# A change to a kernel

A Trainium2 kernel in raw Bass for eight cores. Each change is traced through the code before it is run; then its result is given, and at the end why.

## The inputs

From the reference program:

~~~python
kernel_name = 'mk_adj_resnorm_d1_adj_r2_ba96ea'
_drawn_inputs = setup_inputs
def setup_inputs(seed: int=0):
    np.random.seed(seed)
    _w = jnp.asarray
    def _rec_inputs():
        import jax
        import jax.numpy as jnp
        _gk = jax.random.key(seed)
        x = 7.22e-05 + 1 * jax.random.normal(jax.random.fold_in(_gk, 1), (128, 64, 512), jnp.float32)
        _a = jax.random.bernoulli(jax.random.fold_in(_gk, 2), 0.0625, (64, 64))
        _a = jnp.logical_or(_a, jnp.eye(64, dtype=bool))
        _af = _a.astype(jnp.float32)
        adj = _af
        return (x, adj)
    x, adj = _rec_inputs()
    def _L0_gnn_setup():
        import jax, jax.numpy as jnp
        import numpy as np
        EPS = 1e-08
        def _row_stochastic_causal(A, causal_mask):
            A = A * causal_mask
            deg = jnp.maximum(A.sum(axis=-1, keepdims=True), EPS)
            return A / deg
        key = jax.random.key(seed)
        k = jax.random.split(key, 5)
        B, N, D = (4, 1024, 512)
        s = 1.0 / np.sqrt(D)
        h = jax.random.normal(k[0], (B, N, D), dtype=jnp.float32)
        W_lang = jax.random.normal(k[1], (D, D), dtype=jnp.float32) * s
        W_grav = jax.random.normal(k[2], (D, D), dtype=jnp.float32) * s
        W_V = jax.random.normal(k[3], (D, D), dtype=jnp.float32) * s
        W_O = jax.random.normal(k[4], (D, D), dtype=jnp.float32) * s
        causal_mask = jnp.tril(jnp.ones((N, N), dtype=jnp.float32))
        gate_logit = jnp.zeros((), jnp.float32)
        log_sigma = jnp.zeros((), jnp.float32)
        return {'h': h, 'causal_mask': causal_mask, 'W_lang': W_lang, 'W_grav': W_grav, 'W_V': W_V, 'W_O': W_O, 'gate_logit': gate_logit, 'log_sigma': log_sigma}
    _L0_gnn_all = _L0_gnn_setup()
    _L0_gnn_in = {k: v for k, v in _L0_gnn_all.items() if k in ('W_lang', 'W_grav', 'W_V', 'W_O', 'gate_logit', 'log_sigma')}
    del _L0_gnn_all
    return {'x': x, 'adj': adj, 'L0_gnn_W_lang': _L0_gnn_in['W_lang'], 'L0_gnn_W_grav': _L0_gnn_in['W_grav'], 'L0_gnn_W_V': _L0_gnn_in['W_V'], 'L0_gnn_W_O': _L0_gnn_in['W_O'], 'L0_gnn_gate_logit': _L0_gnn_in['gate_logit'], 'L0_gnn_log_sigma': _L0_gnn_in['log_sigma']}
def setup_inputs(seed=0):
    import zlib
    import numpy as np
    out = dict(_drawn_inputs(seed))
    spreads = {}
    factors = {}
    for name, (base, spread) in spreads.items():
        noise = np.random.default_rng([zlib.crc32(name.encode()), seed]).standard_normal(out[name].shape)
        drawn = base * np.exp(spread * noise) if base else spread * noise
        out[name] = jnp.asarray(drawn.astype(out[name].dtype))
    for name, factor in factors.items():
        out[name] = (out[name] * factor).astype(out[name].dtype)
    return out
~~~

## The kernel

This version passes the check below.

~~~python
from contextlib import ExitStack
import numpy as np
import concourse.bass as bass
from concourse import mybir
from concourse.alu_op_type import AluOpType as ALU
ACT = mybir.ActivationFunctionType
F32 = mybir.dt.float32
F32R = mybir.dt.float32r
AX_X = mybir.AxisListType.X
NCORES = 8
P = 128
EPS_DEG = 1e-8
EPS_LN = 1e-5
LANG, GRAV, VAL, OUT = range(4)
def adj_resnorm(nc, x, xT, wT_lang, wT_grav, w_v, wT_o, adj, gate_logit, log_sigma, out):
    GRAPHS, N, D = x.shape
    DC = D // P
    TILES = 4
    ROWS = TILES * P
    GROUPS = GRAPHS * N // ROWS
    HALF = D // 2
    LATE = GROUPS * TILES - 2
    HALVES = (slice(0, HALF), slice(HALF, D))
    RING = 4
    assert P == 2 * N and ROWS == D == 512 and GROUPS == 2 and DC == TILES
    order = [("z", g, w, j) for g in range(GROUPS) for w in (LANG, GRAV) for j in range(DC)]
    order += [("c", i) for i in range(DC)]
    order += [("v", 0, 0), ("v", 0, 1), ("out", 0, 0), ("v", 0, 2), ("out", 0, 1), ("v", 0, 3), ("out", 0, 2),
              ("v", 1, 0), ("out", 0, 3), ("v", 1, 1), ("out", 1, 0), ("v", 1, 2), ("out", 1, 1),
              ("v", 1, 3, 0), ("out", 1, 2), ("v", 1, 3, 1), ("out", 1, 3, 0), ("out", 1, 3, 1)]
    LAST = (1, TILES - 1)
    JOB = {name: i for i, name in enumerate(order)}
    HI_COUNT = {name: i + 1 for i, name in enumerate([n for n in order if n[0] != "out"])}
    x_rows = x.rearrange("(g t a) n d -> g t (a n) d", t=TILES, a=2)
    out_rows = out.rearrange("(g t a) n d -> g t (a n) d", t=TILES, a=2)
    with ExitStack() as ctx:
        def sb(name, shape, dt=F32):
            return ctx.enter_context(nc.sbuf_tensor(name, shape, dt))
        def ps(name, shape):
            return ctx.enter_context(nc.psum_tensor(name, shape, F32))
        def sem(name):
            return ctx.enter_context(nc.semaphore(name))
        ring = [ps(f"ring{i}", [P, D]) for i in range(RING)]
        gram = ps("gram", [P, TILES, 2, P])
        cross_T = ps("cross_T", [P, TILES, P])
        aux = ps("aux", [P, TILES * P])
        kT_ps = aux[:, :].rearrange("p (t n) -> p t n", n=P)
        spread_ps = aux[:, :].rearrange("p (t w m) -> p t w m", w=2, m=N)
        SPARE = {("z", 0, GRAV, 0): aux[:, :], ("z", 0, GRAV, 1): cross_T[:, :, :].rearrange("p t n -> p (t n)")}
        assert all(RING <= JOB[name] < RING + len(SPARE) for name in SPARE)
        stage = [sb(f"stage{i}", [P, DC, D]) for i in range(4)]
        W_SLOT, XT_SLOT, ROWS_SLOT = (0, 2, 0, 1), (1, 3), (2, 3)
        rows = [stage[s] for s in ROWS_SLOT]
        w_hi = [sb(f"w_hi{i}", [P, DC, D], F32R) for i in range(4)]
        w_lo = [sb(f"w_lo{i}", [P, DC, D], F32R) for i in range(4)]
        hT_hi = [sb(f"hT_hi{i}", [P, DC, ROWS], F32R) for i in range(GROUPS)]
        hT_lo = [sb(f"hT_lo{i}", [P, DC, ROWS], F32R) for i in range(GROUPS)]
        zT = [sb(f"zT{i}", [P, DC, 2, ROWS], F32R) for i in range(2)]
        c_hi, c_lo = w_hi[LANG], w_lo[LANG]
        v_hi, v_lo = w_hi[GRAV], w_lo[GRAV]
        zeros = sb("zeros", [P, 2 * P], F32R)
        ident = sb("ident", [P, P])
        ident_r = sb("ident_r", [P, P], F32R)
        ident_own = sb("ident_own", [P, N])
        adj_own = sb("adj_own", [P, N])
        not_eye = sb("not_eye", [P, N])
        mask = sb("mask", [P, N])
        same_graph = sb("same_graph", [P, P], F32R)
        scal = sb("scal", [P, 9])
        exponent_scale = sb("exponent_scale", [P, TILES])
        w_pair = sb("w_pair", [P, TILES, 2])
        minus_half = sb("minus_half", [P, TILES])
        plus_half = sb("plus_half", [P, TILES])
        ln_eps = sb("ln_eps", [P, 1])
        table_probe = sb("table_probe", [P, 1])
        cross = sb("cross", [P, TILES, 2, N], F32R)
        half_sym = sb("half_sym", [P, TILES, 2, N])
        sym = sb("sym", [P, TILES, 2, N])
        diag = sb("diag", [P, TILES, 2, N])
        lang0 = sb("lang0", [P, TILES, N])
        dist = sb("dist", [P, TILES, N])
        expd = sb("expd", [P, TILES, N])
        att = sb("att", [P, TILES, 2, N])
        att_s = sb("att_s", [P, TILES, 2, N])
        norm2 = sb("norm2", [P, TILES, 2])
        cols = sb("cols", [P, TILES, 2])
        cols_r = sb("cols_r", [P, 2, TILES, 2], F32R)
        cols_d = sb("cols_d", [P, 2, TILES, 2, N], F32R)
        clamped = sb("clamped", [P, TILES])
        exp_bias = sb("exp_bias", [P, TILES])
        rowsum = sb("rowsum", [P, TILES, 2])
        norm = sb("norm", [P, TILES])
        least_sum = sb("least_sum", [P, TILES, 2])
        deg = sb("deg", [P, TILES, 2])
        deg_r = sb("deg_r", [P, TILES, 2])
        factor = sb("factor", [P, TILES, 2])
        k_own = sb("k_own", [P, TILES, N])
        k_split = sb("k_split", [P, TILES, 2, N], F32R)
        kT_hi = sb("kT_hi", [P, TILES, P], F32R)
        kT_lo = sb("kT_lo", [P, TILES, P], F32R)
        stats = sb("stats", [P, GROUPS * TILES, 2, 6])
        moments = sb("moments", [P, GROUPS * TILES, 2])
        var_eps = sb("var_eps", [P, GROUPS * TILES])
        minus_mean = sb("minus_mean", [P, GROUPS * TILES])
        rstd = sb("rstd", [P, GROUPS * TILES])
        shift = sb("shift", [P, GROUPS * TILES])
        stage_loaded = [[sem(f"stage_loaded{i}_{c}") for c in range(DC)] for i in range(4)]
        first_loaded = [sem(f"first_loaded{h}") for h in range(2)]
        first_hi_ready = sem("first_hi_ready")
        rows_loaded = [sem(f"rows_loaded{g}") for g in range(GROUPS)]
        small_loaded = sem("small_loaded")
        out_stored = sem("out_stored")
        w_hi_ready = [sem(f"w_hi_ready{i}") for i in range(4)]
        w_lo_ready = [sem(f"w_lo_ready{i}") for i in range(4)]
        h_hi_ready = [sem(f"h_hi_ready{g}") for g in range(GROUPS)]
        h_lo_ready = [sem(f"h_lo_ready{g}") for g in range(GROUPS)]
        zeros_ready = sem("zeros_ready")
        consts = sem("consts")
        table_ready = sem("table_ready")
        own_ready = sem("own_ready")
        mask_ready = sem("mask_ready")
        scalars = sem("scalars")
        sigma_exp = sem("sigma_exp")
        ring_filled = sem("ring_filled")
        hi_written = sem("hi_written")
        ring_drained = sem("ring_drained")
        gram_filled = sem("gram_filled")
        cross_copied = sem("cross_copied")
        gram_read = sem("gram_read")
        cross_transposed = sem("cross_transposed")
        sym_ready = sem("sym_ready")
        lang0_ready = sem("lang0_ready")
        diag_ready = sem("diag_ready")
        cols_r_ready = sem("cols_r_ready")
        cols_d_ready = sem("cols_d_ready")
        clamp_ready = sem("clamp_ready")
        cols_ready = sem("cols_ready")
        norm_ready = sem("norm_ready")
        spread_filled = sem("spread_filled")
        lang_ready = sem("lang_ready")
        dist_ready = sem("dist_ready")
        exp_ready = sem("exp_ready")
        grav_ready = sem("grav_ready")
        sums_ready = sem("sums_ready")
        factor_ready = sem("factor_ready")
        scaled_ready = sem("scaled_ready")
        k_ready = sem("k_ready")
        k_hi_ready = sem("k_hi_ready")
        k_lo_ready = sem("k_lo_ready")
        kT_filled = sem("kT_filled")
        kT_hi_ready = sem("kT_hi_ready")
        kT_lo_ready = sem("kT_lo_ready")
        stats_ready = sem("stats_ready")
        moments_ready = sem("moments_ready")
        var_ready = sem("var_ready")
        minus_mean_ready = sem("minus_mean_ready")
        rstd_ready = sem("rstd_ready")
        shift_ready = sem("shift_ready")
        last_but_one_ready = sem("last_but_one_ready")
        last_ready = sem("last_ready")
        out_ready = [sem(f"out_ready{g}") for g in range(GROUPS)]
        def slot_of(job):
            return job if job < RING else job - len(SPARE)
        def job_in(slot):
            return slot if slot < RING else slot + len(SPARE)
        def bank(name):
            b = SPARE[name] if name in SPARE else ring[slot_of(JOB[name]) % RING]
            return b[:, 0:HALF] if name[0] in ("v", "out") and len(name) == 4 else b[:, :]
        def columns_of(name):
            return slice(name[3] * HALF, (name[3] + 1) * HALF) if len(name) == 4 else slice(0, D)
        def own(a, graph, *index):
            return a[(slice(graph * N, (graph + 1) * N), *index, slice(graph * N, (graph + 1) * N))]
        def over_tiles(a):
            return a[:, :].rearrange("p (t m) -> p t m", t=1).to_broadcast([P, TILES, N])
        def ident_over_tiles():
            return ident_own[:, :].rearrange("p (t m) -> p t m", t=1).to_broadcast([P, 2 * TILES, N])
        def per_row(a):
            return a.rearrange("p t (w m) -> p (t w) m", m=1).to_broadcast([P, 2 * TILES, N])
        def flat(a):
            return a.rearrange("p t w m -> p (t w) m")
        block = ctx.enter_context(nc.Block())
        @block.sync
        def _(sp):
            def load(slot, c, src):
                sp.dma_start(stage[slot][:, c, :], src).then_inc(stage_loaded[slot][c], 16)
            for c in range(DC):
                load(XT_SLOT[0], c, xT[0, c])
                if c > 0:
                    load(W_SLOT[LANG], c, wT_lang[c])
            for c in range(DC):
                load(W_SLOT[GRAV], c, wT_grav[c])
            for c in range(DC):
                load(XT_SLOT[1], c, xT[1, c])
            sp.wait_ge(w_lo_ready[LANG], DC)
            for c in range(DC):
                load(W_SLOT[VAL], c, w_v[c])
            sp.wait_ge(h_lo_ready[0], DC)
            for c in range(DC):
                load(W_SLOT[OUT], c, wT_o[c])
            sp.wait_ge(w_lo_ready[GRAV], DC)
            sp.dma_start(rows[0][:, :, :], x_rows[0].rearrange("t p d -> p t d")).then_inc(rows_loaded[0], 16)
            for a in range(2):
                sp.dma_start(adj_own[a * N:(a + 1) * N, :], adj).then_inc(small_loaded, 16)
            sp.dma_start(scal[:, 0:1], gate_logit.partition_broadcast(P)).then_inc(small_loaded, 16)
            sp.dma_start(scal[:, 1:2], log_sigma.partition_broadcast(P)).then_inc(small_loaded, 16)
            sp.wait_ge(h_lo_ready[1], DC)
            sp.dma_start(rows[1][:, 0:LAST[1], :],
                         x_rows[1, 0:LAST[1]].rearrange("t p d -> p t d")).then_inc(rows_loaded[1], 16)
            for g in range(GROUPS):
                for t in range(TILES):
                    if (g, t) == LAST:
                        continue
                    if g * TILES + t == LATE:
                        sp.wait_ge(last_but_one_ready, 1)
                    else:
                        sp.wait_ge(out_ready[g], t + 1)
                    sp.dma_start(out_rows[g, t], rows[g][:, t, :]).then_inc(out_stored, 16)
            g, t = LAST
            for half, cols_ in enumerate(HALVES):
                sp.wait_ge(last_ready, half + 1)
                sp.dma_start(out_rows[g, t][:, cols_], rows[g][:, t, cols_]).then_inc(out_stored, 16)
            sp.wait_ge(out_stored, 16 * (GROUPS * TILES + 1))
        @block.gpsimd
        def _(pool):
            pool.memset(ident[:, :], 0.0).then_inc(consts, 1)
            pool.memset(same_graph[:, :].bitcast(F32), 0.0).then_inc(consts, 1)
            pool.memset(minus_half[:, :], -0.5).then_inc(consts, 1)
            pool.memset(plus_half[:, :], 0.5).then_inc(consts, 1)
            pool.memset(ln_eps[:, :], EPS_LN).then_inc(consts, 1)
            pool.memset(least_sum[:, :, :], EPS_DEG).then_inc(consts, 1)
            pool.memset(kT_hi[:, :, :].bitcast(F32), 0.0).then_inc(consts, 1)
            pool.memset(kT_lo[:, :, :].bitcast(F32), 0.0).then_inc(consts, 1)
            pool.wait_ge(consts, 8)
            pool.affine_select(out=ident[:, :], in_=ident[:, :], compare_op=ALU.not_equal, fill=1.0,
                               base=0, pattern=[[-1, P]], channel_multiplier=1).then_inc(consts, 1)
            pool.wait_ge(own_ready, 4)
            pool.tensor_scalar(not_eye[:, :], ident_own[:, :], -1.0, 1.0, ALU.mult, ALU.add).then_inc(consts, 1)
            pool.wait_ge(consts, 10)
            pool.wait_ge(small_loaded, 64)
            pool.tensor_tensor(mask[:, :], adj_own[:, :], not_eye[:, :], ALU.mult).then_inc(mask_ready, 1)
            pool.wait_ge(scalars, 8)
            def norms(g):
                pool.wait_ge(diag_ready, g * 2 + 2)
                pool.tensor_tensor(exp_bias[:, :], norm2[:, :, GRAV], exponent_scale[:, :],
                                   ALU.mult).then_inc(cols_ready, 1)
                pool.tensor_scalar(clamped[:, :], norm2[:, :, LANG], EPS_DEG * EPS_DEG, None,
                                   ALU.max).then_inc(clamp_ready, 1)
                pool.tensor_copy(cols[:, :, GRAV], norm2[:, :, GRAV]).then_inc(cols_ready, 1)
                pool.wait_ge(clamp_ready, g + 1)
                pool.tensor_tensor(cols[:, :, LANG], clamped[:, :], minus_half[:, :],
                                   ALU.pow).then_inc(cols_ready, 1)
                pool.tensor_tensor(norm[:, :], clamped[:, :], plus_half[:, :], ALU.pow).then_inc(norm_ready, 1)
                pool.wait_ge(norm_ready, g * 2 + 1)
                pool.tensor_tensor(least_sum[:, :, LANG], norm[:, :], least_sum[:, :, GRAV],
                                   ALU.mult).then_inc(norm_ready, 1)
            norms(0)
            norms(1)
            for i in range(GROUPS * TILES):
                pool.wait_ge(moments_ready, i + 1)
                pool.tensor_tensor(var_eps[:, i:i + 1], moments[:, i, 1:2], ln_eps[:, :], ALU.add).then_inc(var_ready, 1)
                pool.wait_ge(var_ready, i + 1)
                pool.tensor_tensor(rstd[:, i:i + 1], var_eps[:, i:i + 1], minus_half[:, 0:1],
                                   ALU.pow).then_inc(rstd_ready, 1)
                if i < LATE:
                    pool.tensor_scalar(minus_mean[:, i:i + 1], moments[:, i, 0:1], -1.0, None,
                                       ALU.mult).then_inc(minus_mean_ready, 1)
                    pool.wait_ge(rstd_ready, i + 1)
                    pool.wait_ge(minus_mean_ready, i + 1)
                    pool.tensor_tensor(shift[:, i:i + 1], minus_mean[:, i:i + 1], rstd[:, i:i + 1],
                                       ALU.mult).then_inc(shift_ready, 1)
        @block.tensor
        def _(pe):
            def take(name):
                if JOB[name] >= RING and name not in SPARE:
                    pe.wait_ge(ring_drained, job_in(slot_of(JOB[name]) - RING) + 1)
            def split3(psum, pairs):
                n = 0
                for a_hi, a_lo, b_hi, b_lo in pairs:
                    for a, b in ((a_hi, b_hi), (a_hi, b_lo), (a_lo, b_hi)):
                        n += 1
                        last = pe.matmul(psum, a, b, start=(n == 1), stop=(n == 3 * len(pairs)))
                return last
            def warm_up(n):
                pe.wait_ge(zeros_ready, 1)
                for _ in range(n):
                    pe.matmul(gram[:, 0, :, :], zeros[:, 0:P], zeros[:, :], start=True, stop=True)
            def z_first():
                w, g = LANG, 0
                operands = ((w_hi, hT_hi), (w_hi, hT_lo), (w_lo, hT_hi))
                for c in range(DC - 1):
                    for n, (a, b) in enumerate(operands):
                        if (c, n) == (0, 0):
                            pe.wait_ge(first_hi_ready, 1)
                        else:
                            pe.wait_ge((w_hi_ready[w], h_lo_ready[g], w_lo_ready[w])[n], c + 1)
                        if n == 0:
                            pe.wait_ge(h_hi_ready[g], c + 1)
                        for j in range(DC):
                            if (c, n, j) == (0, 0, DC // 2):
                                pe.wait_ge(w_hi_ready[w], 1)
                            pe.matmul(bank(("z", g, w, j)), a[w][:, c, j * P:(j + 1) * P], b[g][:, c, :],
                                      start=(c == 0 and n == 0), stop=False)
                c = DC - 1
                pe.wait_ge(w_lo_ready[w], DC)
                pe.wait_ge(h_lo_ready[g], DC)
                for j in range(DC):
                    for n, (a, b) in enumerate(operands):
                        last = pe.matmul(bank(("z", g, w, j)), a[w][:, c, j * P:(j + 1) * P], b[g][:, c, :],
                                         start=False, stop=(n == 2))
                    last.then_inc(ring_filled, 1)
            def z_job(g, w, j):
                if j == 0:
                    pe.wait_ge(w_lo_ready[w], DC)
                    pe.wait_ge(h_lo_ready[g], DC)
                name = ("z", g, w, j)
                take(name)
                part = slice(j * P, (j + 1) * P)
                split3(bank(name), [(w_hi[w][:, c, part], w_lo[w][:, c, part], hT_hi[g][:, c, :], hT_lo[g][:, c, :])
                                    for c in range(DC)]).then_inc(ring_filled, 1)
            def c_job(i):
                if i == 0:
                    pe.wait_ge(w_lo_ready[VAL], DC)
                    pe.wait_ge(w_lo_ready[OUT], DC)
                name = ("c", i)
                take(name)
                part = slice(i * P, (i + 1) * P)
                split3(bank(name), [(w_hi[VAL][:, e, part], w_lo[VAL][:, e, part], w_hi[OUT][:, e, :],
                                     w_lo[OUT][:, e, :]) for e in range(DC)]).then_inc(ring_filled, 1)
            def v_job(name):
                _, g, t = name[:3]
                tile, cols_ = slice(t * P, (t + 1) * P), columns_of(name)
                take(name)
                for c in range(DC):
                    if JOB[name] == JOB["v", 0, 0]:
                        pe.wait_ge(ring_drained, JOB["c", c] + 1)
                    for n, (a, b) in enumerate(((hT_hi, c_hi), (hT_hi, c_lo), (hT_lo, c_hi))):
                        last = pe.matmul(bank(name), a[g][:, c, tile], b[:, c, cols_],
                                         start=(c == 0 and n == 0), stop=(c == DC - 1 and n == 2))
                last.then_inc(ring_filled, 1)
            def residual(name):
                _, g, t = name[:3]
                tile = slice(t * P, (t + 1) * P)
                take(name)
                cols_ = columns_of(name)
                first = cols_.start // P
                for i in range((cols_.stop - cols_.start) // P):
                    for n, a in enumerate((hT_hi, hT_lo)):
                        pe.matmul(bank(name)[:, i * P:(i + 1) * P], a[g][:, first + i, tile], ident_r[:, :],
                                  start=(i == 0 and n == 0), stop=False, skip_group_check=True)
            def out_job(name):
                _, g, t = name[:3]
                seeded = (g, t) == LAST
                cols_ = columns_of(name)
                if t == 0:
                    pe.wait_ge(kT_hi_ready, g * 2 + 2)
                    pe.wait_ge(kT_lo_ready, g * 2 + 2)
                if not seeded:
                    take(name)
                v_name = ("v",) + name[1:]
                pe.wait_ge(hi_written, HI_COUNT[v_name])
                for n, (a, b) in enumerate(((kT_hi, v_hi), (kT_lo, v_hi), (kT_hi, v_lo))):
                    if n == 2:
                        pe.wait_ge(ring_drained, JOB[v_name] + 1)
                    last = pe.matmul(bank(name), a[:, t, :], b[:, t, cols_], start=(n == 0 and not seeded),
                                     stop=(n == 2), skip_group_check=seeded)
                last.then_inc(ring_filled, 1)
            def grams(g, w):
                pe.wait_ge(ring_drained, JOB["z", g, w, DC - 1] + 1)
                if (g, w) != (0, LANG):
                    pe.wait_ge(gram_read, (g * 2 + w) * 2)
                for t in range(TILES):
                    tile = slice(t * P, (t + 1) * P)
                    for c in range(DC):
                        last = pe.matmul(gram[:, t, :, :], zT[w][:, c, 0, tile], zT[w][:, c, :, tile],
                                         start=(t % 2 == 0 and c == 0), stop=False, skip_group_check=True)
                    if t % 2 == 1:
                        last.then_inc(gram_filled, 1)
            def cross_transposes(g):
                if g == 0:
                    pe.wait_ge(own_ready, 5)
                pe.wait_ge(cross_copied, g * 4 + 4)
                for t in range(TILES):
                    last = pe.matmul(cross_T[:, t, :], cross[:, t, :, :].rearrange("p w m -> p (w m)"), ident_r[:, :],
                                     start=True, stop=True)
                last.then_inc(cross_transposed, 1)
            def spread(g):
                pe.wait_ge(cols_d_ready, g * 2 + 2)
                if g > 0:
                    pe.wait_ge(kT_lo_ready, g * 2)
                for part in range(2):
                    last = pe.matmul(aux[:, :], same_graph[:, :], cols_d[:, part].rearrange("p t w m -> p (t w m)"),
                                     start=(part == 0), stop=(part == 1))
                last.then_inc(spread_filled, 1)
            def k_transposes(g):
                pe.wait_ge(k_hi_ready, g + 1)
                pe.wait_ge(k_lo_ready, g + 1)
                for t in range(TILES):
                    last = pe.matmul(kT_ps[:, t, :], k_split[:, t, :, :].rearrange("p h m -> p (h m)"), ident_r[:, :],
                                     start=True, stop=True)
                last.then_inc(kT_filled, 1)
            warm_up(16)
            z_first()
            z_job(0, GRAV, 0)
            grams(0, LANG)
            z_job(0, GRAV, 1)
            z_job(0, GRAV, 2)
            z_job(0, GRAV, 3)
            z_job(1, LANG, 0)
            grams(0, GRAV)
            z_job(1, LANG, 1)
            cross_transposes(0)
            z_job(1, LANG, 2)
            z_job(1, LANG, 3)
            z_job(1, GRAV, 0)
            grams(1, LANG)
            spread(0)
            z_job(1, GRAV, 1)
            z_job(1, GRAV, 2)
            z_job(1, GRAV, 3)
            c_job(0)
            grams(1, GRAV)
            c_job(1)
            cross_transposes(1)
            k_transposes(0)
            c_job(2)
            c_job(3)
            v_job(("v", 0, 0))
            v_job(("v", 0, 1))
            spread(1)
            out_job(("out", 0, 0))
            v_job(("v", 0, 2))
            out_job(("out", 0, 1))
            v_job(("v", 0, 3))
            out_job(("out", 0, 2))
            v_job(("v", 1, 0))
            out_job(("out", 0, 3))
            k_transposes(1)
            v_job(("v", 1, 1))
            out_job(("out", 1, 0))
            v_job(("v", 1, 2))
            out_job(("out", 1, 1))
            v_job(("v", 1, 3, 0))
            out_job(("out", 1, 2))
            v_job(("v", 1, 3, 1))
            residual(("out", 1, 3, 0))
            residual(("out", 1, 3, 1))
            out_job(("out", 1, 3, 0))
            out_job(("out", 1, 3, 1))
        @block.scalar
        def _(act):
            def w_part(w, c):
                again = w != GRAV and not (w == VAL and c == 0)
                act.wait_ge(stage_loaded[W_SLOT[w]][c], 32 if again else 16)
                act.activation(w_hi[w][:, c, :], stage[W_SLOT[w]][:, c, :], ACT.Copy).then_inc(w_hi_ready[w], 1)
            def h_part(g, c):
                act.wait_ge(stage_loaded[XT_SLOT[g]][c], 16)
                act.activation(hT_hi[g][:, c, :], stage[XT_SLOT[g]][:, c, :], ACT.Copy).then_inc(h_hi_ready[g], 1)
            def hi(name, dst):
                act.wait_ge(ring_filled, JOB[name] + 1)
                act.activation(dst, bank(name), ACT.Copy).then_inc(hi_written, 1)
            def z_part(g, w, j):
                hi(("z", g, w, j), zT[w][:, j, 0, :])
            def c_part(i):
                hi(("c", i), c_hi[:, i, :])
            def v_part(name):
                hi(name, v_hi[:, name[2], columns_of(name)])
            def cross_copies(g, w):
                act.wait_ge(gram_filled, (g * 2 + w) * 2 + 2)
                for a in range(2):
                    act.activation(cross[a * N:(a + 1) * N, :, w, :], own(gram, a, slice(0, TILES), 1),
                                   ACT.Copy).then_inc(cross_copied, 1)
            def exps(g):
                act.wait_ge(cols_ready, g * 3 + 3)
                act.wait_ge(dist_ready, g + 1)
                for t in range(TILES):
                    act.activation(expd[:, t, :], dist[:, t, :], ACT.Exp, bias=exp_bias[:, t:t + 1],
                                   scale=scal[:, 7:8]).then_inc(exp_ready, 1)
            def k_part(g):
                act.wait_ge(k_ready, g + 1)
                act.activation(k_split[:, :, 0, :], k_own[:, :, :], ACT.Copy).then_inc(k_hi_ready, 1)
            def kT_part(g):
                act.wait_ge(kT_filled, g + 1)
                for part, (kT, ready) in enumerate(((kT_hi, kT_hi_ready), (kT_lo, kT_lo_ready))):
                    for a in range(2):
                        act.activation(own(kT, a, slice(0, TILES)),
                                       kT_ps[part * N:(part + 1) * N, :, a * N:(a + 1) * N],
                                       ACT.Copy).then_inc(ready, 1)
            def normalise(g, t):
                i = g * TILES + t
                act.wait_ge(shift_ready, i + 1)
                act.activation(rows[g][:, t, :], rows[g][:, t, :], ACT.Identity, bias=shift[:, i:i + 1],
                               scale=rstd[:, i:i + 1]).then_inc(out_ready[g], 1)
            for half, cols_ in enumerate(HALVES):
                act.dma_start(stage[W_SLOT[LANG]][:, 0, cols_], wT_lang[0][:, cols_]).then_inc(first_loaded[half], 16)
            act.wait_ge(zeros_ready, 1)
            act.activation(table_probe[:, :], zeros[:, 0:1].bitcast(F32), ACT.Copy).then_inc(table_ready, 1)
            for c in range(DC):
                h_part(0, c)
            for c in range(DC):
                w_part(GRAV, c)
            for j in range(DC):
                z_part(0, LANG, j)
            h_part(1, 0)
            h_part(1, 1)
            z_part(0, GRAV, 0)
            h_part(1, 2)
            h_part(1, 3)
            cross_copies(0, LANG)
            w_part(VAL, 0)
            w_part(VAL, 1)
            z_part(0, GRAV, 1)
            w_part(VAL, 2)
            w_part(VAL, 3)
            z_part(0, GRAV, 2)
            w_part(OUT, 0)
            w_part(OUT, 1)
            z_part(0, GRAV, 3)
            w_part(OUT, 2)
            w_part(OUT, 3)
            z_part(1, LANG, 0)
            cross_copies(0, GRAV)
            act.wait_ge(small_loaded, 64)
            act.activation(scal[:, 2:3], scal[:, 0:1], ACT.Exp, scale=-1.0).then_inc(sigma_exp, 1)
            act.activation(scal[:, 3:4], scal[:, 1:2], ACT.Exp).then_inc(sigma_exp, 1)
            z_part(1, LANG, 1)
            z_part(1, LANG, 2)
            z_part(1, LANG, 3)
            z_part(1, GRAV, 0)
            cross_copies(1, LANG)
            exps(0)
            z_part(1, GRAV, 1)
            z_part(1, GRAV, 2)
            k_part(0)
            z_part(1, GRAV, 3)
            c_part(0)
            cross_copies(1, GRAV)
            c_part(1)
            kT_part(0)
            c_part(2)
            c_part(3)
            v_part(("v", 0, 0))
            v_part(("v", 0, 1))
            exps(1)
            v_part(("v", 0, 2))
            k_part(1)
            v_part(("v", 0, 3))
            v_part(("v", 1, 0))
            kT_part(1)
            v_part(("v", 1, 1))
            normalise(0, 0)
            v_part(("v", 1, 2))
            normalise(0, 1)
            normalise(0, 2)
            v_part(("v", 1, 3, 0))
            normalise(0, 3)
            v_part(("v", 1, 3, 1))
            normalise(1, 0)
            normalise(1, 1)
        @block.vector
        def _(dve):
            def gate_and_sigma():
                dve.wait_ge(sigma_exp, 2)
                dve.tensor_scalar(scal[:, 4:5], scal[:, 2:3], 1.0, None, ALU.add).then_inc(scalars, 1)
                dve.tensor_tensor(scal[:, 6:7], scal[:, 3:4], scal[:, 3:4], ALU.mult).then_inc(scalars, 1)
                dve.wait_ge(scalars, 2)
                dve.reciprocal(scal[:, 5:6], scal[:, 4:5]).then_inc(scalars, 1)
                dve.reciprocal(scal[:, 8:9], scal[:, 6:7]).then_inc(scalars, 1)
                dve.wait_ge(scalars, 4)
                dve.tensor_scalar(scal[:, 7:8], scal[:, 8:9], -0.5, None, ALU.mult).then_inc(scalars, 1)
                dve.tensor_copy(w_pair[:, :, 0], scal[:, 5:6].to_broadcast([P, TILES])).then_inc(scalars, 1)
                dve.wait_ge(scalars, 6)
                dve.tensor_scalar(w_pair[:, :, 1], w_pair[:, :, 0], -1.0, 1.0, ALU.mult, ALU.add).then_inc(scalars, 1)
                dve.wait_ge(scalars, 7)
                dve.tensor_copy(exponent_scale[:, :], scal[:, 7:8].to_broadcast([P, TILES])).then_inc(scalars, 1)
            def lo(name, dst, hi_part):
                dve.wait_ge(hi_written, HI_COUNT[name])
                dve.tensor_tensor(dst, bank(name), hi_part.bitcast(F32), ALU.subtract).then_inc(ring_drained, 1)
            def w_part(w, c):
                dve.wait_ge(w_hi_ready[w], c + 1)
                dve.tensor_tensor(w_lo[w][:, c, :], stage[W_SLOT[w]][:, c, :], w_hi[w][:, c, :].bitcast(F32),
                                  ALU.subtract).then_inc(w_lo_ready[w], 1)
            def h_part(g, c):
                dve.wait_ge(h_hi_ready[g], c + 1)
                dve.tensor_tensor(hT_lo[g][:, c, :], stage[XT_SLOT[g]][:, c, :], hT_hi[g][:, c, :].bitcast(F32),
                                  ALU.subtract).then_inc(h_lo_ready[g], 1)
            def z_part(g, w, j):
                lo(("z", g, w, j), zT[w][:, j, 1, :], zT[w][:, j, 0, :])
            def c_part(i):
                lo(("c", i), c_lo[:, i, :], c_hi[:, i, :])
            def v_part(name):
                t, cols_ = name[2], columns_of(name)
                lo(name, v_lo[:, t, cols_], v_hi[:, t, cols_])
            def half_symmetric(g, w):
                dve.wait_ge(cross_copied, (g * 2 + w) * 2 + 2)
                for a in range(2):
                    dve.tensor_tensor(half_sym[a * N:(a + 1) * N, :, w, :], own(gram, a, slice(0, TILES), 0),
                                      cross[a * N:(a + 1) * N, :, w, :].bitcast(F32),
                                      ALU.add).then_inc(gram_read, 1)
            def symmetric(g):
                dve.wait_ge(gram_read, g * 4 + 4)
                dve.wait_ge(cross_transposed, g + 1)
                for w in (LANG, GRAV):
                    for a in range(2):
                        rows_a = slice(a * N, (a + 1) * N)
                        dve.tensor_tensor(sym[rows_a, :, w, :], cross_T[w * N:(w + 1) * N, :, rows_a],
                                          half_sym[rows_a, :, w, :], ALU.add).then_inc(sym_ready, 1)
                dve.wait_ge(sym_ready, g * 4 + 4)
            def cosines(g):
                if g == 0:
                    dve.wait_ge(mask_ready, 1)
                dve.scalar_tensor_tensor(out=lang0[:, :, :], in0=sym[:, :, LANG, :], scalar=0.0,
                                         in1=over_tiles(mask), op0=ALU.max, op1=ALU.mult).then_inc(lang0_ready, 1)
            def squared_norms(g):
                dve.tensor_tensor(flat(diag[:, :, :, :]), flat(sym[:, :, :, :]), ident_over_tiles(),
                                  ALU.mult).then_inc(diag_ready, 1)
                dve.wait_ge(diag_ready, g * 2 + 1)
                dve.tensor_reduce(norm2[:, :, :], diag[:, :, :, :], AX_X, ALU.add).then_inc(diag_ready, 1)
            def columns(g):
                dve.wait_ge(cols_ready, g * 3 + 3)
                dve.tensor_copy(cols_r[:, 0], cols[:, :, :]).then_inc(cols_r_ready, 1)
                dve.wait_ge(cols_r_ready, g * 2 + 1)
                dve.tensor_tensor(cols_r[:, 1], cols[:, :, :], cols_r[:, 0].bitcast(F32),
                                  ALU.subtract).then_inc(cols_r_ready, 1)
                dve.wait_ge(cols_r_ready, g * 2 + 2)
                for part in range(2):
                    dve.tensor_tensor(flat(cols_d[:, part]), ident_over_tiles(), per_row(cols_r[:, part].bitcast(F32)),
                                      ALU.mult).then_inc(cols_d_ready, 1)
            def distances(g):
                dve.wait_ge(spread_filled, g + 1)
                dve.scalar_tensor_tensor(out=dist[:, :, :], in0=sym[:, :, GRAV, :], scalar=-2.0,
                                         in1=spread_ps[:, :, GRAV, :], op0=ALU.mult,
                                         op1=ALU.add).then_inc(dist_ready, 1)
                dve.wait_ge(lang0_ready, g + 1)
                dve.tensor_tensor(att[:, :, LANG, :], lang0[:, :, :], spread_ps[:, :, LANG, :],
                                  ALU.mult).then_inc(lang_ready, 1)
            def gravity(g):
                dve.wait_ge(exp_ready, g * TILES + TILES)
                dve.scalar_tensor_tensor(out=att[:, :, GRAV, :], in0=expd[:, :, :], scalar=1.0,
                                         in1=over_tiles(mask), op0=ALU.min, op1=ALU.mult).then_inc(grav_ready, 1)
                dve.wait_ge(grav_ready, g + 1)
                dve.wait_ge(lang_ready, g + 1)
                dve.tensor_reduce(rowsum[:, :, :], att[:, :, :, :], AX_X, ALU.add).then_inc(sums_ready, 1)
                dve.wait_ge(norm_ready, g * 2 + 2)
                dve.wait_ge(sums_ready, g * 2 + 1)
                dve.tensor_tensor(deg[:, :, :], rowsum[:, :, :], least_sum[:, :, :], ALU.max).then_inc(sums_ready, 1)
                dve.wait_ge(sums_ready, g * 2 + 2)
                dve.reciprocal(deg_r[:, :, :], deg[:, :, :]).then_inc(factor_ready, 1)
                dve.wait_ge(factor_ready, g * 2 + 1)
                dve.tensor_tensor(factor[:, :, :], deg_r[:, :, :], w_pair[:, :, :],
                                  ALU.mult).then_inc(factor_ready, 1)
            def combine(g):
                dve.wait_ge(factor_ready, g * 2 + 2)
                dve.tensor_tensor(flat(att_s[:, :, :, :]), flat(att[:, :, :, :]), per_row(factor[:, :, :]),
                                  ALU.mult).then_inc(scaled_ready, 1)
                dve.wait_ge(scaled_ready, g + 1)
                dve.tensor_tensor(k_own[:, :, :], att_s[:, :, LANG, :], att_s[:, :, GRAV, :],
                                  ALU.add).then_inc(k_ready, 1)
            def k_part(g):
                dve.wait_ge(k_hi_ready, g + 1)
                dve.tensor_tensor(k_split[:, :, 1, :], k_own[:, :, :], k_split[:, :, 0, :].bitcast(F32),
                                  ALU.subtract).then_inc(k_lo_ready, 1)
            def residual(g, t):
                if t == 0:
                    dve.wait_ge(rows_loaded[g], 16)
                name = ("out", g, t)
                dve.wait_ge(ring_filled, JOB[name] + 1)
                dve.tensor_tensor(rows[g][:, t, :], bank(name), rows[g][:, t, :], ALU.add).then_inc(ring_drained, 1)
            def statistics(g, t):
                dve.wait_ge(ring_drained, JOB["out", g, t] + 1)
                dve.bn_stats(stats[:, g * TILES + t, 0, :], rows[g][:, t, :]).then_inc(stats_ready, 1)
            def half_statistics(half):
                name = ("out", *LAST, half)
                dve.wait_ge(ring_filled, JOB[name] + 1)
                dve.bn_stats(stats[:, GROUPS * TILES - 1, half, :], bank(name)).then_inc(stats_ready, 1)
            def aggregate(g, t):
                i = g * TILES + t
                halves = 2 if (g, t) == LAST else 1
                dve.wait_ge(stats_ready, i + halves)
                dve.bn_aggr(moments[:, i, :],
                            stats[:, i, 0:halves, :].rearrange("p h s -> p (h s)")).then_inc(moments_ready, 1)
            def normalise(g, t):
                i = g * TILES + t
                dve.wait_ge(rstd_ready, i + 1)
                dve.tensor_scalar(rows[g][:, t, :], rows[g][:, t, :], moments[:, i, 0:1], rstd[:, i:i + 1],
                                  ALU.subtract, ALU.mult).then_inc(last_but_one_ready, 1)
            def normalise_half(half):
                name = ("out", *LAST, half)
                g, t = LAST
                i = g * TILES + t
                dve.wait_ge(rstd_ready, i + 1)
                dve.tensor_scalar(rows[g][:, t, columns_of(name)], bank(name), moments[:, i, 0:1], rstd[:, i:i + 1],
                                  ALU.subtract, ALU.mult).then_inc(last_ready, 1)
            dve.memset(zeros[:, :].bitcast(F32), 0.0).then_inc(zeros_ready, 1)
            for c in range(DC):
                if c == 0:
                    for half, ready in enumerate((first_hi_ready, w_hi_ready[LANG])):
                        dve.wait_ge(first_loaded[half], 16)
                        dve.tensor_copy(w_hi[LANG][:, 0, HALVES[half]],
                                        stage[W_SLOT[LANG]][:, 0, HALVES[half]]).then_inc(ready, 1)
                else:
                    dve.wait_ge(stage_loaded[W_SLOT[LANG]][c], 16)
                    dve.tensor_copy(w_hi[LANG][:, c, :], stage[W_SLOT[LANG]][:, c, :]).then_inc(w_hi_ready[LANG], 1)
                h_part(0, c)
                w_part(LANG, c)
            dve.wait_ge(consts, 9)
            for a in range(2):
                dve.memset(own(same_graph, a).bitcast(F32), 1.0).then_inc(own_ready, 1)
                dve.tensor_copy(ident_own[a * N:(a + 1) * N, :], own(ident, a)).then_inc(own_ready, 1)
            dve.tensor_copy(ident_r[:, :], ident[:, :]).then_inc(own_ready, 1)
            for c in range(DC):
                w_part(GRAV, c)
            for j in range(DC):
                z_part(0, LANG, j)
            h_part(1, 0)
            h_part(1, 1)
            z_part(0, GRAV, 0)
            h_part(1, 2)
            h_part(1, 3)
            w_part(VAL, 0)
            w_part(VAL, 1)
            z_part(0, GRAV, 1)
            half_symmetric(0, LANG)
            w_part(VAL, 2)
            w_part(VAL, 3)
            z_part(0, GRAV, 2)
            w_part(OUT, 0)
            w_part(OUT, 1)
            z_part(0, GRAV, 3)
            w_part(OUT, 2)
            w_part(OUT, 3)
            z_part(1, LANG, 0)
            half_symmetric(0, GRAV)
            z_part(1, LANG, 1)
            gate_and_sigma()
            symmetric(0)
            squared_norms(0)
            cosines(0)
            z_part(1, LANG, 2)
            z_part(1, LANG, 3)
            columns(0)
            z_part(1, GRAV, 0)
            half_symmetric(1, LANG)
            distances(0)
            z_part(1, GRAV, 1)
            gravity(0)
            combine(0)
            z_part(1, GRAV, 2)
            k_part(0)
            z_part(1, GRAV, 3)
            c_part(0)
            half_symmetric(1, GRAV)
            c_part(1)
            symmetric(1)
            squared_norms(1)
            cosines(1)
            c_part(2)
            c_part(3)
            columns(1)
            v_part(("v", 0, 0))
            v_part(("v", 0, 1))
            distances(1)
            residual(0, 0)
            gravity(1)
            v_part(("v", 0, 2))
            combine(1)
            residual(0, 1)
            v_part(("v", 0, 3))
            k_part(1)
            statistics(0, 0)
            residual(0, 2)
            aggregate(0, 0)
            statistics(0, 1)
            v_part(("v", 1, 0))
            aggregate(0, 1)
            residual(0, 3)
            statistics(0, 2)
            statistics(0, 3)
            v_part(("v", 1, 1))
            aggregate(0, 2)
            aggregate(0, 3)
            residual(1, 0)
            statistics(1, 0)
            v_part(("v", 1, 2))
            aggregate(1, 0)
            residual(1, 1)
            statistics(1, 1)
            v_part(("v", 1, 3, 0))
            aggregate(1, 1)
            residual(1, 2)
            statistics(1, 2)
            v_part(("v", 1, 3, 1))
            aggregate(1, 2)
            half_statistics(0)
            half_statistics(1)
            aggregate(1, 3)
            normalise(1, 2)
            normalise_half(0)
            normalise_half(1)
def build_program(shapes):
    nc = bass.Bass("TRN2", target_bir_lowering=False)
    args = [nc.dram_tensor(name, shape, F32, kind="ExternalInput").ap() for name, shape in shapes.items()]
    out = nc.dram_tensor("out", shapes["x"], F32, kind="ExternalOutput").ap()
    adj_resnorm(nc, *args, out)
    return nc
def kernel(x, adj, L0_gnn_W_lang, L0_gnn_W_grav, L0_gnn_W_V, L0_gnn_W_O, L0_gnn_gate_logit, L0_gnn_log_sigma):
    from concourse.bass_utils import run_bass_kernel_spmd
    x = np.asarray(x)
    graphs, n, d = x.shape
    rows_per_group = d
    groups = graphs * n // (NCORES * rows_per_group)
    chunks = d // P
    def chunked(w):
        return np.ascontiguousarray(np.asarray(w).reshape(chunks, P, d))
    def transposed(w):
        return chunked(np.asarray(w).T)
    shared = {
        "wT_lang": transposed(L0_gnn_W_lang),
        "wT_grav": transposed(L0_gnn_W_grav),
        "w_v": chunked(L0_gnn_W_V),
        "wT_o": transposed(L0_gnn_W_O),
        "adj": np.ascontiguousarray(np.asarray(adj)),
        "gate_logit": np.asarray(L0_gnn_gate_logit).reshape(1),
        "log_sigma": np.asarray(L0_gnn_log_sigma).reshape(1),
    }
    x_cores = x.reshape(NCORES, graphs // NCORES, n, d)
    xT_cores = x.reshape(NCORES, groups, rows_per_group, chunks, P).transpose(0, 1, 3, 4, 2)
    in_maps = [{"x": np.ascontiguousarray(x_cores[c]), "xT": np.ascontiguousarray(xT_cores[c]), **shared}
               for c in range(NCORES)]
    nc = build_program({name: a.shape for name, a in in_maps[0].items()})
    res = run_bass_kernel_spmd(nc, in_maps, core_ids=list(range(NCORES)))
    return np.concatenate([res.results[c]["out"] for c in range(NCORES)], axis=0)
~~~

## The check

Each version is built for the chip and then run in the instruction-level simulator with its race detector on. The run must end, and the outputs must be finite and agree with the reference within bounds. A version can fail by a data race, a semaphore race, a deadlock, NaN or inf, wrong values, a read of memory that it has not written, or a refusal by the build. The simulator fills memory that was never written with NaN and refuses most reads of bytes that still belong to an earlier tile. The race detector takes semaphore waits and drains, with what follows from them, as order. Queue order serves between TensorE's matmuls and transposes, except in the row-tile case below; on another engine it does not order a compute instruction's write after an earlier compute instruction's read, whatever the distance. It also counts as data races, when nothing orders them, two engines on one PSUM bank and 32-partition quadrant, reads included; two matmuls from different row tiles of one tiling mode into one bank and quadrant; and two Pool instructions in which different Q7 cores both read or both write the same 16 partitions, the cores being counted from each operand's start partition. A wait on an engine's compute instruction covers its earlier compute instructions. Most reads of SBUF or PSUM bytes last written under another tensor's name are refused, padding included.

## Change 1, to the kernel above

~~~diff
--- before.py
+++ after.py
@@ -105,8 +105,10 @@
         rstd = sb("rstd", [P, GROUPS * TILES])
         shift = sb("shift", [P, GROUPS * TILES])
         stage_loaded = [[sem(f"stage_loaded{i}_{c}") for c in range(DC)] for i in range(4)]
-        first_loaded = [sem(f"first_loaded{h}") for h in range(2)]
-        first_hi_ready = sem("first_hi_ready")
+        first_w_loaded = [sem(f"first_w_loaded{h}") for h in range(2)]
+        first_h_loaded = [sem(f"first_h_loaded{h}") for h in range(2)]
+        first_w_hi_ready = sem("first_w_hi_ready")
+        first_h_hi_ready = sem("first_h_hi_ready")
         rows_loaded = [sem(f"rows_loaded{g}") for g in range(GROUPS)]
         small_loaded = sem("small_loaded")
         out_stored = sem("out_stored")
@@ -183,10 +185,12 @@
         def _(sp):
             def load(slot, c, src):
                 sp.dma_start(stage[slot][:, c, :], src).then_inc(stage_loaded[slot][c], 16)
-            for c in range(DC):
+            for half, cols_ in enumerate(HALVES):
+                sp.dma_start(stage[XT_SLOT[0]][:, 0, cols_], xT[0, 0][:, cols_]).then_inc(first_h_loaded[half], 16)
+            load(XT_SLOT[0], 1, xT[0, 1])
+            for c in range(2, DC):
                 load(XT_SLOT[0], c, xT[0, c])
-                if c > 0:
-                    load(W_SLOT[LANG], c, wT_lang[c])
+                load(W_SLOT[LANG], c, wT_lang[c])
             for c in range(DC):
                 load(W_SLOT[GRAV], c, wT_grav[c])
             for c in range(DC):
@@ -287,26 +291,36 @@
             def z_first():
                 w, g = LANG, 0
                 operands = ((w_hi, hT_hi), (w_hi, hT_lo), (w_lo, hT_hi))
+                def product(c, n, j, cols_=slice(0, D), start=False):
+                    a, b = operands[n]
+                    pe.matmul(bank(("z", g, w, j))[:, cols_], a[w][:, c, j * P:(j + 1) * P], b[g][:, c, cols_],
+                              start=start, stop=False, skip_group_check=j < DC // 2)
+                pe.wait_ge(first_w_hi_ready, 1)
+                pe.wait_ge(first_h_hi_ready, 1)
+                for j in range(DC // 2):
+                    product(0, 0, j, HALVES[0], start=True)
+                pe.wait_ge(h_hi_ready[g], 1)
+                for j in range(DC // 2):
+                    product(0, 0, j, HALVES[1])
+                pe.wait_ge(w_hi_ready[w], 1)
+                for j in range(DC // 2, DC):
+                    product(0, 0, j, start=True)
                 for c in range(DC - 1):
-                    for n, (a, b) in enumerate(operands):
+                    for n in range(len(operands)):
                         if (c, n) == (0, 0):
-                            pe.wait_ge(first_hi_ready, 1)
-                        else:
-                            pe.wait_ge((w_hi_ready[w], h_lo_ready[g], w_lo_ready[w])[n], c + 1)
+                            continue
+                        pe.wait_ge((w_hi_ready[w], h_lo_ready[g], w_lo_ready[w])[n], c + 1)
                         if n == 0:
                             pe.wait_ge(h_hi_ready[g], c + 1)
                         for j in range(DC):
-                            if (c, n, j) == (0, 0, DC // 2):
-                                pe.wait_ge(w_hi_ready[w], 1)
-                            pe.matmul(bank(("z", g, w, j)), a[w][:, c, j * P:(j + 1) * P], b[g][:, c, :],
-                                      start=(c == 0 and n == 0), stop=False)
+                            product(c, n, j)
                 c = DC - 1
                 pe.wait_ge(w_lo_ready[w], DC)
                 pe.wait_ge(h_lo_ready[g], DC)
                 for j in range(DC):
                     for n, (a, b) in enumerate(operands):
                         last = pe.matmul(bank(("z", g, w, j)), a[w][:, c, j * P:(j + 1) * P], b[g][:, c, :],
-                                         start=False, stop=(n == 2))
+                                         start=False, stop=(n == 2), skip_group_check=j < DC // 2)
                     last.then_inc(ring_filled, 1)
             def z_job(g, w, j):
                 if j == 0:
@@ -398,7 +412,7 @@
                     last = pe.matmul(kT_ps[:, t, :], k_split[:, t, :, :].rearrange("p h m -> p (h m)"), ident_r[:, :],
                                      start=True, stop=True)
                 last.then_inc(kT_filled, 1)
-            warm_up(16)
+            warm_up(18)
             z_first()
             z_job(0, GRAV, 0)
             grams(0, LANG)
@@ -449,7 +463,7 @@
         @block.scalar
         def _(act):
             def w_part(w, c):
-                again = w != GRAV and not (w == VAL and c == 0)
+                again = w != GRAV and c > 0
                 act.wait_ge(stage_loaded[W_SLOT[w]][c], 32 if again else 16)
                 act.activation(w_hi[w][:, c, :], stage[W_SLOT[w]][:, c, :], ACT.Copy).then_inc(w_hi_ready[w], 1)
             def h_part(g, c):
@@ -491,10 +505,15 @@
                 act.activation(rows[g][:, t, :], rows[g][:, t, :], ACT.Identity, bias=shift[:, i:i + 1],
                                scale=rstd[:, i:i + 1]).then_inc(out_ready[g], 1)
             for half, cols_ in enumerate(HALVES):
-                act.dma_start(stage[W_SLOT[LANG]][:, 0, cols_], wT_lang[0][:, cols_]).then_inc(first_loaded[half], 16)
+                act.dma_start(stage[W_SLOT[LANG]][:, 0, cols_], wT_lang[0][:, cols_]).then_inc(first_w_loaded[half], 16)
+            act.dma_start(stage[W_SLOT[LANG]][:, 1, :], wT_lang[1]).then_inc(stage_loaded[W_SLOT[LANG]][1], 16)
             act.wait_ge(zeros_ready, 1)
             act.activation(table_probe[:, :], zeros[:, 0:1].bitcast(F32), ACT.Copy).then_inc(table_ready, 1)
-            for c in range(DC):
+            for half, ready in enumerate((first_h_hi_ready, h_hi_ready[0])):
+                act.wait_ge(first_h_loaded[half], 16)
+                act.activation(hT_hi[0][:, 0, HALVES[half]], stage[XT_SLOT[0]][:, 0, HALVES[half]],
+                               ACT.Copy).then_inc(ready, 1)
+            for c in range(1, DC):
                 h_part(0, c)
             for c in range(DC):
                 w_part(GRAV, c)
@@ -580,6 +599,8 @@
                 dve.tensor_tensor(w_lo[w][:, c, :], stage[W_SLOT[w]][:, c, :], w_hi[w][:, c, :].bitcast(F32),
                                   ALU.subtract).then_inc(w_lo_ready[w], 1)
             def h_part(g, c):
+                if (g, c) == (0, 0):
+                    dve.wait_ge(first_h_hi_ready, 1)
                 dve.wait_ge(h_hi_ready[g], c + 1)
                 dve.tensor_tensor(hT_lo[g][:, c, :], stage[XT_SLOT[g]][:, c, :], hT_hi[g][:, c, :].bitcast(F32),
                                   ALU.subtract).then_inc(h_lo_ready[g], 1)
@@ -693,8 +714,8 @@
             dve.memset(zeros[:, :].bitcast(F32), 0.0).then_inc(zeros_ready, 1)
             for c in range(DC):
                 if c == 0:
-                    for half, ready in enumerate((first_hi_ready, w_hi_ready[LANG])):
-                        dve.wait_ge(first_loaded[half], 16)
+                    for half, ready in enumerate((first_w_hi_ready, w_hi_ready[LANG])):
+                        dve.wait_ge(first_w_loaded[half], 16)
                         dve.tensor_copy(w_hi[LANG][:, 0, HALVES[half]],
                                         stage[W_SLOT[LANG]][:, 0, HALVES[half]]).then_inc(ready, 1)
                 else:
~~~

### Trace

1. The diff, hunk by hunk.
 - Semaphores: `first_loaded` and `first_hi_ready` become `first_w_loaded[2]`, `first_h_loaded[2]`, `first_w_hi_ready`, `first_h_hi_ready`.
 - SP: xT[0,0] goes to stage[1] chunk 0 in two column halves on `first_h_loaded`; xT[0,1] is loaded alone; the c = 2, 3 pairs follow. wT_lang[1] leaves SP.
 - PE `z_first`: the (c, n) = (0, 0) products for banks j = 0, 1 are split into column halves; `skip_group_check` is set for j < 2.
 - `warm_up` goes from 16 to 18 matmuls on `gram`.
 - ACT `w_part`: the `again` condition changes.
 - ACT prologue: issues the wT_lang[1] DMA to stage[0] chunk 1, and rounds hT_hi[0] chunk 0 in halves.
 - DVE `h_part(0, 0)`: an extra wait. DVE prologue: renames.

2. Semaphore budget. Before the change: 16 for stage_loaded, 19 more down to `h_lo_ready`, 7 from `zeros_ready` to `sigma_exp`, 37 from `ring_filled` to `last_ready`, and 2 for `out_ready`, which is 81. Three more give 84, and the Trainium skill's big-picture page gives 256 per core. No SBUF or PSUM is added.

3. Do the stage counts still match their waits? `W_SLOT = (0, 2, 0, 1)`, `XT_SLOT = (1, 3)`.
 - stage_loaded[0][0]: wT_lang[0] uses `first_w_loaded`, so only w_v[0] adds 16. VAL, c = 0 has `again` false and waits for 16.
 - stage_loaded[0][1]: ACT's DMA adds 16, w_v[1] adds 16. DVE waits for 16; VAL, c = 1 waits for 32.
 - stage_loaded[0][2] and [3]: SP's LANG loads, then VAL, reaching 32 with `again` true.
 - stage_loaded[1][0]: xT[0,0] no longer adds to it, so only wT_o[0] gives 16. OUT, c = 0 formerly waited for 32, which would now hang; the new `w != GRAV and c > 0` makes it 16.
 - stage_loaded[1][1..3]: xT gives 16, wT_o gives 32. `h_part(0, c)` waits for 16 and OUT waits for 32.
 - Slots 2 and 3 stay at 16 for GRAV and xT[1].
 Every wait is reachable and names the right load.

4. stage_loaded[0][1] is now incremented from two DMA queues. Can the increments mix, so that DVE's wait for 16 is met by parts of both? SP issues w_v only after `sp.wait_ge(w_lo_ready[LANG], DC)`. DVE raises that count to 4 after `w_part(LANG, 1)`, which stands behind its `wait_ge(stage_loaded[W_SLOT[LANG]][c], 16)`. The first DMA has therefore landed completely before the second is issued. The same chain orders the write after write on stage[0] chunk 1, and the reads there are DVE's `tensor_copy` and subtraction, both covered by `w_lo_ready`. No semaphore race stands here.

5. stage[1] chunk 0 and hT_hi[0] chunk 0. ACT waits `first_h_loaded[0] >= 16`, copies columns 0:256 and increments `first_h_hi_ready`; then it waits for half 1, copies 256:512 and increments `h_hi_ready[0]` to 1. The loop `range(1, DC)` brings it to 2, 3, 4, so the later thresholds of c + 1 keep their meaning. Each half has its own load semaphore, so neither wait can be filled by the other DMA. The destination is an F32R tile written by an ACT Copy, with both operands in SBUF on matching [128, 256] patterns.

6. Does DVE see both halves before `h_part(0, 0)` reads all 512 columns? It waits for `first_h_hi_ready >= 1` and `h_hi_ready[0] >= 1`, so both ACT copies are complete. Both DMAs are also covered, since ACT passed their waits first. DVE's subtraction reads stage and hT_hi after that. SP overwrites stage[1] chunk 0 with wT_o[0] after `h_lo_ready[0] >= 4`, which follows those ACT and DVE reads.

7. PE waits on the first products.
 - j = 0, 1 on columns 0:256: weights `w_hi[LANG][:, 0, 0:128]` and `[128:256]`, written by DVE's first half (`first_w_hi_ready`); moving columns 0:256 written by ACT's first half (`first_h_hi_ready`).
 - j = 0, 1 on columns 256:512: same weights, moving columns after `h_hi_ready[g] >= 1`.
 - j = 2, 3 full width: weights at columns 256:512 after `w_hi_ready[w] >= 1`; moving operand already covered.
 ACT writing 256:512 while PE reads 0:256 touches disjoint bytes. The loop skips (0, 0); n = 1 waits for `h_lo_ready >= 1`, n = 2 for `w_lo_ready >= 1`. At c = 1 n = 0 waits for both hi counts at 2; at c = 2 for 3. The c = 3 tail takes the lo counts at 4.

8. PSUM: the second halves of ring0 and ring1 are written with start false on memory no earlier matmul wrote. Does that add onto NaN? The Trainium skill's PSUM page says the first matmul clears the bits of the whole 2 KiB bank in the quadrants written, and a later matmul overwrites where the bit is clear. Ring j is one bank, 512 fp32, and M = 128 covers all four quadrants. So start on columns 0:256 clears 256:512 as well, and the following half overwrites and sets its bits. Products n = 1, 2 and c = 1 to 3 then add over all 512 columns. Per column the sum keeps its 12 terms exactly once: one split product plus 11 full ones.

9. Could the group check refuse the changed regions? For j < 2 every matmul of the group carries `skip_group_check=True`: `product` and the c = 3 tail, whose expression is also `j < DC // 2`. For j = 2, 3 the group opens full width with start and ends with stop at n = 2, with no skip. `bank(...)[:, cols_]` has the slicing form that `residual` builds. The 256-column moving operand is under 512.

10. Ring readers: ACT waits `ring_filled >= JOB + 1`, incremented only by the c = 3, n = 2 matmul of each j, and TensorE matmuls complete in program order by the Trainium skill's TensorE page. No reader enters a ring bank during the split products.

11. Start-up cycle? SP's first loads have no wait. ACT issues three DMAs, then needs `zeros_ready`, which is DVE's first instruction. DVE next needs only ACT's DMAs, then ACT's two half copies, which need SP's loads. `warm_up(18)` needs `zeros_ready` and writes `gram` before any other user of it. No cycle forms. SP's c = 2, 3 loop plus xT[0,1], ACT's wT_lang[1] and the half loads cover all eight chunks once.

12. Weighing: the riskiest new access is the start-false write of columns 256:512 in ring0 and ring1, closed by the preceding `start=True` on the same bank. Next is the shared stage_loaded[0][1], closed by `sp.wait_ge(w_lo_ready[LANG], DC)`. The changed OUT threshold agrees with its lone increment. The forecast is a pass.

Verdict before the run: it passes the check (chance of passing: 93 in 100).

### Result

The version passed the check. It also gave the right result on a Trainium2 chip.

## Why change 1 passed

A near version deadlocked:

~~~text
DeadlockException: Deadlock detected!
simulate(): machine quiescent with 5 timeline(s) still parked — deadlock:
  Core 0: ACT is stuck at I-839 (EventSemaphore, just before kernel.py:468): stage_loaded1_0 (Sem104) is 16 and must be >= 32. Everything found on this core that adds to it has run; SP I-67 (DMACopy, kernel.py:187) is the last in program order.
  Core 0: PE is stuck at I-363 (EventSemaphore, just before kernel.py:388): ring_drained (Sem147) is 7 and must be >= 8. DVE I-1023 (TensorTensor, kernel.py:596) would add 1, but comes 5 instructions after I-1018, where DVE is stuck; 28 more instructions would add to it.
[cut]
~~~

From that version to this one:

~~~diff
--- before.py
+++ after.py
@@ -464,5 +464,5 @@
         def _(act):
             def w_part(w, c):
-                again = w != GRAV and not (w == VAL and c == 0)
+                again = w != GRAV and c > 0
                 act.wait_ge(stage_loaded[W_SLOT[w]][c], 32 if again else 16)
                 act.activation(w_hi[w][:, c, :], stage[W_SLOT[w]][:, c, :], ACT.Copy).then_inc(w_hi_ready[w], 1)
~~~

The easiest place to break was chunk 0 of stage slot 1. The change sends `xT[0, 0]` in two halves on `first_h_loaded`, so it no longer adds 16 to `stage_loaded[1][0]`; only the later `wT_o[0]` load does. `again = w != GRAV and c > 0` lowers ACT's threshold for (OUT, 0) to match that lone 16.

The near version kept `not (w == VAL and c == 0)`, which makes `again` true for (OUT, 0) and asks for 32. Its message says so: ACT is stuck with `stage_loaded1_0` at 16, needing 32, and every increment found has run. In the original kernel the same expression was safe, because `load(XT_SLOT[0], c, xT[0, c])` with c = 0 supplied the first 16.

The PE line follows. DVE reaches `w_part(OUT, 0)` after seven drains (four LANG, three GRAV), and it sits there, at I-1018, five instructions before the eighth drain, since `w_hi_ready[OUT]` never rises. PE's wait for 8 fits `grams(0, GRAV)`.

The code and message decide this: a threshold must not exceed what its loads add. The split PSUM product holds because `start=True` clears the bits of the whole bank, as step 8 says.

The trace in hindsight. Step 3 decided it: it recounted `stage_loaded[1][0]` as one increment of 16, said the former 32 "would now hang", and named the new `c > 0` test. The near run shows that hang. Step 8's start-false write of columns 256:512 and step 9's group check are borne out by the pass and, for the values, by the chip run. The semaphore total of 84 in step 2 recounts correctly. Step 4's order on `stage_loaded[0][1]` rests on `sp.wait_ge(w_lo_ready[LANG], DC)`; the detector raised nothing there.

To carry over. When a load moves to a new semaphore, recount every later wait on the old one, including those of the next load into the same stage slot, and check each threshold against the increments that remain.
